# A change to a kernel

A Trainium2 kernel in raw Bass. Each change is traced through the code before it is run; then its result is given, and at the end why.

## The inputs

From the reference program:

~~~python
kernel_name = 'mk_adaln_d4_jaxref_r8_5e1dcc'
~~~

The reference program's inputs, by name, type and shape:

~~~text
L0_attn_hidden_states: float32 [4, 512, 256]
L0_attn_conv_w: float32 [8192, 1, 4]
L0_attn_w_qkv: float32 [256, 8192]
L0_attn_w_z: float32 [256, 4096]
L0_attn_w_b: float32 [256, 32]
L0_attn_w_a: float32 [256, 32]
L0_attn_w_out: float32 [4096, 256]
L0_attn_dt_bias: float32 [32]
L0_attn_A_log: float32 [32]
L0_attn_norm_w: float32 [128]
L0_ffn_gate_w: float32 [16, 256]
L0_ffn_w1: bfloat16 [16, 176, 256]
L0_ffn_w2: bfloat16 [16, 256, 176]
L0_ffn_w3: bfloat16 [16, 176, 256]
L0_ffn_sw1: bfloat16 [352, 256]
L0_ffn_sw2: bfloat16 [256, 352]
L0_ffn_sw3: bfloat16 [352, 256]
L0_c: float32 [4, 256]
L0_wmod: float32 [256, 1536]
L1_attn_wq: float32 [256, 3072]
L1_attn_wkv_a: float32 [256, 128]
L1_attn_kv_norm_w: float32 [64]
L1_attn_wkv_b: float32 [64, 4096]
L1_attn_wo: float32 [2048, 256]
L1_ffn_wq_gate: int32 [704, 256]
L1_ffn_s_gate: float32 [704]
L1_ffn_wq_up: int32 [704, 256]
L1_ffn_s_up: float32 [704]
L1_ffn_wq_down: int32 [256, 704]
L1_ffn_s_down: float32 [256]
L1_c: float32 [4, 256]
L1_wmod: float32 [256, 1536]
L2_attn_Wq_w: float32 [256, 256]
L2_attn_Wq_b: float32 [256]
L2_attn_Wo_w: float32 [256, 256]
L2_attn_Wo_b: float32 [256]
L2_attn_rms_w: float32 [256]
L2_ffn_select_weight: float32 [8, 256, 8]
L2_ffn_select_mean_diff: float32 [8, 256]
L2_ffn_imp_center: float32 [8]
L2_ffn_imp_slope: float32 [8]
L2_ffn_lora_update: float32 [8, 256, 8]
L2_ffn_lora_degen: float32 [8, 256, 8]
L2_ffn_bias_w: float32 [8, 256]
L2_ffn_debias_w: float32 [8, 256]
L2_c: float32 [4, 256]
L2_wmod: float32 [256, 1536]
L3_attn_Wq: float32 [256, 256]
L3_attn_Wk: float32 [256, 256]
L3_attn_Wv: float32 [256, 256]
L3_attn_Wo: float32 [256, 256]
L3_ffn_W1: float32 [1024, 256]
L3_ffn_W2: float32 [256, 1024]
L3_ffn_W3: float32 [1024, 256]
L3_c: float32 [4, 256]
L3_wmod: float32 [256, 1536]
~~~

## The kernel

This version passes the check below. Parts that the changes do not touch are left out, as marked.

~~~python
from contextlib import ExitStack
import numpy as np
import concourse.bass as bass
from concourse import mybir
ALU = mybir.AluOpType
ACT = mybir.ActivationFunctionType
AX_X = mybir.AxisListType.X
F32 = mybir.dt.float32
BF16 = mybir.dt.bfloat16
I32 = mybir.dt.int32
P = 128
NB, S, D = 4, 512, 256
# ... lines 13 to 35 left out
def mask_bc(mask, k):
    return mask.unsqueeze(1).to_broadcast([mask.shape[0], k, mask.shape[1]])
# ... lines 38 to 59 left out
class Core:
    def __init__(self, nc, ctx, dram):
# ... lines 62 to 71 left out
        self.neglt = sb("mask_neglt", [P, P])
# ... lines 73 to 81 left out
        self.bank = [ctx.enter_context(nc.psum_tensor(f"bank{i}", [P, 512], F32)) for i in range(8)]
def opening(k):
    nc, d = k.nc, k.dram
    with Phase(nc, "mod") as ph:
# ... lines 86 to 98 left out
        with nc.Block() as block:
            @block.sync
            def _(sp):
# ... lines 102 to 107 left out
                for i, m in enumerate((k.ident, k.le, k.gt, k.neglt, k.causal, k.blockneg)):
# ... lines 109 to 119 left out
            def _(act):
                act.wait_ge(c_in, 16 * LAYERS)
                act.activation(cT[:, :, :, :], cT[:, :, :, :], ACT.Silu).then_inc(silu, 1)
                for l in range(LAYERS):
                    act.wait_ge(gates, l + 1)
                    act.activation(raw[rows(l), :], k.bank[1][rows(l), :], ACT.Copy, scale=4.0).then_inc(raw_s, 1)
# ... lines 126 to 165 left out
def layernorm(k, layer, half, loads=None, fill=None):
    nc = k.nc
    NT = NB * NC
# ... lines 169 to 227 left out
def add_gated(dve, k, half, b, banks, tmp, tmp_s, out_s, n0):
    for i in range(2):
        g = k.gate[:, half, b, :] if isinstance(b, int) else k.gate[:, half, bass.ds(b, 1), :].rearrange("p o d -> p (o d)")
        dve.tensor_tensor(tmp[:, i, :, :], banks[i][:, :].rearrange("p (t d) -> p t d", t=2), mask_bc(g, 2),
# ... lines 232 to 356 left out
HEADS = range(RPH)
# ... lines 358 to 366 left out
    return sum(s % NC > 1 for s in range(t + 1))
def delta_pipeline(k, ph, gates, rates):
    nc, d = k.nc, k.dram
    sb, sem = ph.sb, ph.sem
    wkq = sb("w_kq", [P, KD, 2 * DH])
    wvz = sb("w_vz", [P, KD, 2 * RPH * DH])
    ckq = sb("conv_kq", [P, 2, TAPS])
    cv = sb("conv_v", [P, RPH, TAPS])
    wo = sb("wo", [P, RPH, D])
    wob = sb("wo_gated", [P, RPH, NB, D])
    nw = sb("norm_w", [P, 1])
    kq = sb("kq", [P, 2, 2, NB, S])
    vr = sb("v", [P, RPH, NB, S])
    zs = sb("zs", [P, 2, NB, RPH, DH])
    kt = sb("k_tok", [P, 2, NC - 1, NB, DH])
    cg = sb("cur_gates", [P, 2, RPH, 5, NC, NB])
    ss = sb("ss", [P, 2, 2, NC, NB])
    sse = sb("sse", [P, 2, 2, NC, NB])
    rec = sb("rec", [P, 2, 2, NC, NB])
    vsc = sb("vscale", [P, 2, NC, NB])
    fh = sb("fh", [P, 2, NC, NB])
    f2 = sb("f2", [P, 2, NC, NB])
    R = sb("R", [P, 2, RPH, NC, NB])
    RU = sb("RU", [P, 2, RPH, NC, NB])
    nG = sb("nG", [P, 2, RPH, NC, NB])
    kkm = sb("kkm", [P, NB, P])
    qkm = sb("qkm", [P, NB, P])
    ms = sb("ms", [P, RPH, NB])
    rho = sb("rho", [P, 3, RPH, NB])
    per = lambda name: [sb(f"{name}{j}", [P, NB, P]) for j in HEADS]
    inj, et, vs, ttb = per("inj"), per("et"), per("vs"), per("ttb")
    pto, x0, zz, ww, yy, St = per("pto"), per("x0"), per("zz"), per("ww"), per("yy"), per("S")
    ar = [sb(f"rates{j}", [P, NB * P]) for j in HEADS]
# ... lines 400 to 406 stand in the diff
        v_et v_u v_t v_w v_t0 v_x0 v_u2 v_qs v_o v_y v_s p_y2 p_in p_nt p_pt p_sd""".split()
    hs = [{n: sem(f"{n}{j}") for n in names} for j in HEADS]
    bank = k.bank
    b4 = lambda i: bank[i][:, :].rearrange("p (b n) -> p b n", b=NB)
    Q_BANK, S_BANK, PJ_A, PJ_B, R_BANK = (0, 7), (1, 2), 3, 4, (5, 6)
    halves = (slice(0, HALF), slice(HALF, P))
    LO, HI = halves
    TS, CT, EYE = (3, 0, 2, 0, 2, 0), 1, 3
    MOVED = (slice(1, 4, 2), slice(0, 2), slice(1, 3), slice(0, 2))
    T_AT = (1, 0, 1, 0, 0)
    def power(i, j):
        return c0[j] if i == 0 else c_odd[j] if i % 2 else c_even[j]
    def target(j, p):
        return halves[p if j == 0 else 1 - p]
    rec_chunk = lambda t: (t - 1) % NC
    rec_par = lambda t: (t // NC - (t % NC == 0)) % 2
    next_chunk = lambda t: (t + 1) % NC
    next_par = lambda t: ((t + 1) // NC) % 2
    order = lambda t: max(t, 0)
    key = lambda par, c, b: kq[:, par, 1, b, c * P:(c + 1) * P]
    query = lambda par, c, b: kq[:, par, 0, b, c * P:(c + 1) * P]
    def count(q, n):
        return ITEMS * q + n if q >= 0 else n - V_ITEMS
    def turned(q, n):
        return 2 * NC * max(q, 0) + n
    def raw(q, n):
        if n < V_ITEMS:
            return vr[:, n // NB, n % NB, :]
        return kq[:, (q + 1) % 2, 1 if n < V_ITEMS + K_ITEMS else 0, n % NB, :]
    def taps(n):
        if n < V_ITEMS:
            return cv[:, n // NB, :]
        return ckq[:, 1 if n < V_ITEMS + K_ITEMS else 0, :]
# ... lines 440 to 445 left out
    def each(pe, out_bank, lhs, rhs):
        for b in range(NB):
            last = pe.matmul(bank[out_bank][:, b * P:(b + 1) * P], lhs(b), rhs(b), start=True, stop=True)
        return last
# ... lines 450 to 453 left out
    def project(pe, q, n):
        N = count(q, n)
        if n == 0:
            after(pe, s["v_cv"], N)
            after(pe, s["vz_in"], 32 * q)
        elif n == 1:
            after(pe, s["a_sq"], 2 * NC * q)
# ... lines 461 to 463 left out
            pe.wait_ge(s["v_cv"], N)
        if n == V_ITEMS:
            after(pe, s["kq_in"], 32 * q)
        w = wvz[:, :, n // NB * DH:(n // NB + 1) * DH] if n < V_ITEMS else \
            wkq[:, :, DH:2 * DH] if n < V_ITEMS + K_ITEMS else wkq[:, :, 0:DH]
        for kk in range(KD):
            last = pe.matmul(pj_bank(n), w[:, kk, :], k.hT[:, kk, n % NB, :], start=(kk == 0), stop=(kk == KD - 1))
        last.then_inc(s["t_pj"], 1)
    def project_z(pe, q, m):
        if m == 0:
            pe.wait_ge(s["v_cv"], count(q, V_ITEMS))
        elif m == 4:
            pe.wait_ge(s["a_sq"], turned(q, NC))
        else:
            pe.wait_ge(s["a_z"], 2 * NC * q + m)
        for i in range(2):
            for kk in range(KD):
                last = pe.matmul(bank[PJ_B][:, i * D:(i + 1) * D],
                                 k.hT[:, kk, 2 * (m % 2) + i, m // 2 * P:(m // 2 + 1) * P],
                                 wvz[:, kk, RPH * DH:], start=(kk == 0), stop=(kk == KD - 1))
        last.then_inc(s["t_zp"], 1)
    def turn_kq(pe, q, n):
        if n == 0:
            after(pe, s["a_z"], 2 * NC * q + 4)
            pe.wait_ge(s["a_si"], count(q, V_ITEMS + K_ITEMS))
        if n == NC:
            after(pe, s["a_z"], 2 * NC * q + 8)
            pe.wait_ge(s["a_si"], count(q, ITEMS))
        after(pe, s["a_sq"], turned(q, n) if n % NC or q < 0 else 0)
        f = key if n < NC else query
        each_turned(pe, PJ_B, lambda b: f((q + 1) % 2, n % NC, b)).then_inc(s["t_kq"], 1)
    def rec_free(pe, t, j):
        if t >= 0 and t % NC:
# ... lines 497 to 510 stand in the diff
            after(pe, hs[j]["a_u12"], t)
            for b in range(NB):
                for p in halves:
                    last = pe.matmul(pow_bank(j)[p, b, :], c0[j][p, b, :], turn[j][p, EYE, b, :], start=True, stop=True)
            last.then_inc(hs[j]["t_flip"], 1)
    def next_power(pe, t, i):
        for j in HEADS:
            pe.wait_ge(hs[j]["a_ct"], 5 * t + i + 1)
            after(pe, hs[j]["a_c"], 4 * t + i if i else 0)
        for b in range(NB):
            for p in range(2):
                for j in HEADS:
                    last = pe.matmul(pow_bank(j)[target(j, p), b, :], turn[j][halves[p], CT, b, :], power(i, j)[halves[p], b, :],
                                     start=True, stop=True)
        last.then_inc(s["t_c"], 1)
    def next_turned(pe, t, i):
        for j in HEADS:
            if i:
                pe.wait_ge(hs[j]["v_t"], 5 * t + i)
            else:
                after(pe, hs[j]["a_xs"], t)
        for b in range(NB):
            for p in range(2):
                for j in HEADS:
                    if i < 4:
                        out, moved = turn_bank(j)[target(j, p), b, :, :], turn[j][halves[p], MOVED[i], b, :]
                    else:
                        out, moved = turn_bank(j)[target(j, p), b, T_AT[i], :], turn[j][halves[p], TS[i], b, :]
                    last = pe.matmul(out, power(i, j)[halves[p], b, :], moved, start=True, stop=True)
        last.then_inc(s["t_q"], 1)
    def inverse(pe, t):
        for j in HEADS:
            pe.wait_ge(hs[j]["v_w"], t + 1)
# ... lines 544 to 548 left out
        last.then_inc(s["t_t11"], 1)
# ... lines 550 to 554 left out
        last.then_inc(s["t_inv"], 1)
    def corner_left(pe, t):
# ... lines 557 to 561 left out
        last.then_inc(s["t_xs"], 1)
    def corner(pe, t):
# ... lines 564 to 568 left out
        last.then_inc(s["t_u12"], 1)
    def v_turn(pe, t, j):
        c = rec_chunk(t)
        if c == 0:
            pe.wait_ge(s["a_si"], count(t // NC, V_ITEMS))
        after(pe, s["v_acc"], t)
        each_turned(pe, R_BANK[j], lambda b: vr[:, j, b, c * P:(c + 1) * P]).then_inc(hs[j]["t_vt"], 1)
    def ks(pe, t, j):
        par, c = rec_par(t), rec_chunk(t)
        pe.wait_ge(hs[j]["a_vs"], t + 1)
        after(pe, hs[j]["v_s"], open_chunks(t - 1))
        each(pe, R_BANK[j], lambda b: key(par, c, b), lambda b: St[j][:, b, :]).then_inc(hs[j]["t_ks"], 1)
    def z_prod(pe, t, j):
        h, c = hs[j], rec_chunk(t)
        if c:
            pe.wait_ge(h["v_x0"], carried(t))
        else:
            pe.wait_ge(h["a_vs"], t + 1)
        after(pe, h["a_u12"], t)
        src = x0[j] if c else vs[j]
        each(pe, R_BANK[j], lambda b: ttb[j][:, b, :], lambda b: src[:, b, :]).then_inc(h["t_z"], 1)
    def qs(pe, t, j):
        par, c = rec_par(t), rec_chunk(t)
        pe.wait_ge(hs[j]["a_zs"], t + 1)
        each(pe, R_BANK[j], lambda b: query(par, c, b), lambda b: St[j][:, b, :]).then_inc(hs[j]["t_qs"], 1)
    def pu(pe, t, j):
        h = hs[j]
        pe.wait_ge(h["a_zs"], t + 1)
        if rec_chunk(t):
            pe.wait_ge(h["v_qs"], carried(t))
        after(pe, h["p_pt"], t)
        each(pe, R_BANK[j], lambda b: pto[j][:, b, :], lambda b: zz[j][:, b, :]).then_inc(h["t_pu"], 1)
    def ku(pe, t, j):
        h, par, c = hs[j], rec_par(t), rec_chunk(t)
        pe.wait_ge(h["v_u2"], open_chunks(t))
        if c:
            pe.wait_ge(h["v_o"], carried(t))
        else:
            pe.wait_ge(h["v_y"], t + 1)
        each(pe, R_BANK[j], lambda b: kt[:, par, c, b, :], lambda b: x0[j][:, b, :]).then_inc(h["t_ku"], 1)
    def y_turn(pe, t, j, more=True):
# ... lines 610 to 616 stand in the diff
        for i in HEADS: pe.wait_ge(hs[i]["a_yt"], t + 1)
        if c == 0:
            pe.wait_ge(s["p_wb"], t // NC + 1)
        for b in range(NB):
            last = pe.matmul(bank[R_BANK[b // 2]][:, (b % 2) * D:(b % 2 + 1) * D], ww[j][:, b, :],
                             wob[:, j, b, :], start=(j == 0 and b % 2 == 0), stop=(j == RPH - 1 and b % 2 == 1),
                             skip_group_check=True)
        if j == RPH - 1:
            last.then_inc(s["t_wo"], 1)
    def tensor_stage(pe, t):
        q, a = t // NC, t % NC
        old = rec_chunk(t) > 0
        flip(pe, t)
        if a == 0: project(pe, q, 0)
        if a == 1: project_z(pe, q, 0)
        if a == 2: project(pe, q, 12)
        if a == 3: project_z(pe, q, 6)
        for j in HEADS: v_turn(pe, t, j)
        next_power(pe, t, 0)
        next_turned(pe, t, 0)
        if old:
            for j in HEADS: ks(pe, t, j)
        if a == 0: project(pe, q, 1)
        if a == 1: project(pe, q, 8)
        if a == 2: project(pe, q, 13)
        if a == 3: project_z(pe, q, 7)
        next_power(pe, t, 1)
        next_turned(pe, t, 1)
        for j in HEADS: z_prod(pe, t, j)
        if a == 0: project(pe, q, 2)
        if a == 1: project_z(pe, q, 1)
        if a == 2: turn_kq(pe, q, 0)
        if a == 3: turn_kq(pe, q, 4)
        next_power(pe, t, 2)
        next_turned(pe, t, 2)
        if old:
            for j in HEADS: qs(pe, t, j)
        if a == 0: project(pe, q, 3)
        if a == 1: project(pe, q, 9)
        if a == 2: project(pe, q, 14)
        if a == 3: turn_kq(pe, q, 5)
        next_power(pe, t, 3)
        next_turned(pe, t, 3)
        for j in HEADS: pu(pe, t, j)
        if a == 0: project(pe, q, 4)
        if a == 1:
            project_z(pe, q, 2)
            project(pe, q, 10)
        if a == 2:
            turn_kq(pe, q, 1)
            project(pe, q, 15)
        if a == 3: turn_kq(pe, q, 6)
        next_power(pe, t, 4)
        next_turned(pe, t, 4)
        if a:
            for j in HEADS: ku(pe, t, j)
        if a == 0:
            project(pe, q, 5)
            project(pe, q, 6)
        if a == 1: project_z(pe, q, 3)
        if a == 2:
            turn_kq(pe, q, 2)
# ... lines 679 to 686 stand in the diff
        for j in HEADS: y_turn(pe, t, j)
        if a == 0: project(pe, q, 7)
        if a == 2: project_z(pe, q, 5)
        corner(pe, t)
        for j in HEADS: w_out(pe, t, j)
    def tap(act, q, n):
        N = count(q, n)
        act.wait_ge(s["t_pj"], N + 1)
        if n % NB == 0 and n < V_ITEMS:
            act.wait_ge(hs[n // NB]["t_vt"], NC * q + 1)
        if n == V_ITEMS and q >= 0:
            for j in HEADS: act.wait_ge(hs[j]["t_ks"], carried(NC * q))
        if n == V_ITEMS + K_ITEMS and q >= 0:
            for j in HEADS: act.wait_ge(hs[j]["t_qs"], carried(NC * q))
        act.activation(raw(q, n), pj_bank(n), ACT.Copy, scale=taps(n)[:, TAPS - 1:TAPS]).then_inc(s["a_pj"], 1)
    def silu(act, q, n):
        N = count(q, n)
        act.wait_ge(s["v_cv"], N + 1)
        act.activation(raw(q, n), raw(q, n), ACT.Silu).then_inc(s["a_si"], 1)
    def silu_z(act, q, m):
        act.wait_ge(s["t_zp"], 2 * NC * q + m + 1)
        for j in HEADS: after(act, hs[j]["v_y"], NC * q + m // 2)
        out = zs[:, m // 2 % 2, 2 * (m % 2):2 * (m % 2) + 2, :, :].rearrange("p b j n -> p (b j n)")
        act.activation(out, bank[PJ_B][:, :], ACT.Silu).then_inc(s["a_z"], 1)
    def squares(act, q, n):
        par, N = (q + 1) % 2, turned(q, n)
        act.wait_ge(s["t_kq"], N + 1)
        if n < NC - 1:
            act.activation(kt[:, par, n, :, :], b4(PJ_B), ACT.Copy)
        if q >= 0:
            act.wait_ge(s["t_wo"], NC * q + (2 if n < NC else 3))
        after(act, s["v_ss"], N - 1)
        act.activation(ww[n % 2][:, :, :], b4(PJ_B), ACT.Square).then_inc(s["a_sq"], 1)
    def v_scaled(act, t, j):
        h, par, c = hs[j], rec_par(t), rec_chunk(t)
        act.wait_ge(h["t_vt"], t + 1)
        if c == 0:
            after(act, s["p_vec"], t // NC)
        after(act, h["t_z"], t)
        after(act, h["v_x0"], carried(t - 1))
        for b in range(NB):
            last = act.activation(vs[j][:, b, :], bank[R_BANK[j]][:, b * P:(b + 1) * P], ACT.Copy,
                                  scale=vsc[:, par, c, b:b + 1])
        last.then_inc(h["a_vs"], 1)
    def turned_start(act, t, j):
        act.wait_ge(hs[j]["t_flip"], t + 1)
        act.activation(turn[j][:, CT, :, :], pow_bank(j), ACT.Copy).then_inc(hs[j]["a_ct"], 1)
    def keep_power(act, t, i, j):
        act.wait_ge(s["t_c"], 5 * t + i + 1)
        act.activation(power(i + 1, j)[:, :, :], pow_bank(j), ACT.Copy).then_inc(hs[j]["a_c"], 1)
    def keep_turned(act, t, i, j):
        act.wait_ge(s["t_q"], 5 * t + i + 1)
        act.activation(turn[j][:, CT, :, :], turn_bank(j)[:, :, 1 - T_AT[i], :], ACT.Copy).then_inc(hs[j]["a_ct"], 1)
    def first_block(act, t, j):
        act.wait_ge(s["t_t11"], t + 1)
        act.activation(c_even[j][LO, :, :], turn_bank(j)[LO, :, 0, :], ACT.Copy).then_inc(hs[j]["a_t11"], 1)
    def diagonal(act, t, j):
        act.wait_ge(s["t_inv"], t + 1)
        act.wait_ge(hs[j]["t_z"], t + 1)
        for half in halves:
            last = act.activation(ttb[j][half, :, half], pow_bank(j)[half, :, :], ACT.Copy)
        last.then_inc(hs[j]["a_inv"], 1)
    def left_copy(act, t, j):
        act.wait_ge(s["t_xs"], t + 1)
        act.activation(off[j][HI, :, :], turn_bank(j)[HI, :, 0, :], ACT.Copy).then_inc(hs[j]["a_xs"], 1)
    def corner_copy(act, t, j):
# ... lines 753 to 761 stand in the diff
        after(act, h["t_pu"], t)
        after(act, h["v_u2"], open_chunks(t - 1))
        act.activation(zz[j][:, :, :], b4(R_BANK[j]), ACT.Copy).then_inc(h["a_zs"], 1)
    def mean_sq(act, t, j):
        h = hs[j]
        act.wait_ge(h["v_y"], t + 1)
        after(act, s["p_rho"], t)
        for b in range(NB):
            last = act.activation(zz[j][:, b, :], yy[j][:, b, :], ACT.Square, accum_out=ms[:, j, b:b + 1])
        last.then_inc(h["a_ms"], 1)
    def y_copy(act, t, j):
        q, a = t // NC, t % NC
        act.wait_ge(hs[j]["t_yt"], t + 1)
        if a > 1:
            act.wait_ge(s["v_ss"], turned(q, NC if a == 2 else 2 * NC))
        act.activation(ww[j][:, :, :], b4(R_BANK[j]), ACT.Copy).then_inc(hs[j]["a_yt"], 1)
    def scalar_stage(act, t):
        q, a = t // NC, t % NC
        for j in HEADS: turned_start(act, t, j)
        for j in HEADS: v_scaled(act, t, j)
        if a == 0: tap(act, q, 0)
        if a == 1: silu_z(act, q, 0)
        if a == 2: tap(act, q, 12)
        if a == 3: silu_z(act, q, 6)
        for j in HEADS: keep_power(act, t, 0, j)
        for j in HEADS: keep_turned(act, t, 0, j)
        if a == 0: tap(act, q, 1)
        if a == 1: tap(act, q, 8)
        if a == 2: tap(act, q, 13)
        if a == 3: silu_z(act, q, 7)
        for j in HEADS: keep_power(act, t, 1, j)
        for j in HEADS: keep_turned(act, t, 1, j)
        for j in HEADS: z_copy(act, t, j)
# ... lines 795 to 858 left out
    def convolve(dve, q, n):
        N = count(q, n)
        dve.wait_ge(s["a_pj"], N + 1)
        for i in range(1, TAPS):
            if i > 1:
                dve.wait_ge(s["v_cs"], 2 * N + i - 1)
            y = raw(q, n)[:, i:S]
            dve.scalar_tensor_tensor(y, pj_bank(n)[:, 0:S - i], taps(n)[:, TAPS - 1 - i:TAPS - i], y,
                                     ALU.mult, ALU.add).then_inc(s["v_cs" if i < TAPS - 1 else "v_cv"], 1)
    def norms(dve, q, n):
        N = turned(q, n)
        dve.wait_ge(s["a_sq"], N + 1)
        dve.tensor_reduce(ss[:, (q + 1) % 2, n // NC, n % NC, :], ww[n % 2][:, :, :], AX_X, ALU.add).then_inc(s["v_ss"], 1)
    def key_vectors(dve, q):
        par, n = (q + 1) % 2, max(q, 0)
        dve.wait_ge(s["v_ss"], turned(q, NC))
        dve.tensor_scalar(sse[:, par, 0, :, :], ss[:, par, 0, :, :], 1.0e-6, None, ALU.add).then_inc(s["v_sse"], 1)
        dve.wait_ge(s["v_sse"], 2 * n + 1)
        dve.reciprocal(rec[:, par, 0, :, :], sse[:, par, 0, :, :]).then_inc(s["v_vec"], 1)
        dve.wait_ge(s["v_vec"], 7 * n + 1)
        dve.wait_ge(s["p_cg"], n + 1)
        for j in HEADS:
            dve.tensor_tensor(R[:, par, j, :, :], cg[:, par, j, 1, :, :], rec[:, par, 0, :, :], ALU.mult).then_inc(s["v_vec"], 1)
            dve.tensor_scalar(nG[:, par, j, :, :], cg[:, par, j, 2, :, :], -1.0, None, ALU.mult).then_inc(s["v_vec"], 1)
        dve.wait_ge(s["v_vec"], 7 * n + 5)
        for j in HEADS:
            dve.tensor_tensor(RU[:, par, j, :, :], R[:, par, j, :, :], cg[:, par, j, 3, :, :], ALU.mult).then_inc(s["v_vec"], 1)
    def query_vectors(dve, q):
        par, n = (q + 1) % 2, max(q, 0)
        dve.wait_ge(s["v_ss"], turned(q, 2 * NC))
        dve.tensor_scalar(sse[:, par, 1, :, :], ss[:, par, 1, :, :], 1.0e-6, None, ALU.add).then_inc(s["v_sse"], 1)
        dve.wait_ge(s["v_sse"], 2 * n + 2)
        dve.reciprocal(rec[:, par, 1, :, :], sse[:, par, 1, :, :]).then_inc(s["v_q"], 1)
        dve.wait_ge(s["v_q"], 2 * n + 1)
        dve.tensor_scalar(f2[:, par, :, :], rec[:, par, 1, :, :], 1.0 / (DH * DH), None, ALU.mult).then_inc(s["v_q"], 1)
    def scaled_out(dve, q):
        dve.wait_ge(s["wo_in"], 16 * (q + 1))
        dve.tensor_scalar(wo[:, :, :], wo[:, :, :], nw[:, 0:1], None, ALU.mult).then_inc(s["v_wo"], 1)
# ... lines 897 to 903 stand in the diff
        dve.wait_ge(h["p_in"], order(t) + 1)
        after(dve, h["p_nt"], t + 1)
        after(dve, h["p_pt"], t + 1)
        dve.tensor_tensor_scan(et[j][:, :, :].rearrange("p b n -> p (b n)"), ar[j][:, :],
                               inj[j][:, :, :].rearrange("p b n -> p (b n)"), 0.0, ALU.mult, ALU.add)\
            .then_inc(h["v_et"], 1)
    def start_power(dve, t, j):
        h = hs[j]
        dve.wait_ge(h["v_et"], order(t) + 1)
        dve.wait_ge(s["v_kk"], order(t) + 1)
        after(dve, s["t_q"], 5 * t + 1)
        for half in halves:
            last = dve.tensor_tensor(c0[j][half, :, :], kkm[half, :, half], et[j][half, :, half], ALU.mult)
        last.then_inc(h["v_u"], 1)
    def grow(dve, t, i, j):
        h = hs[j]
        dve.wait_ge(s["t_q"], 5 * t + i + 1)
        if i < 4:
            dve.wait_ge(h["a_ct"], 5 * t + i + 2)
        old, new, add = turn[j][:, TS[i], :, :], turn[j][:, TS[i + 1], :, :], turn_bank(j)[:, :, T_AT[i], :]
        if i == 0 or j == 0:
            last = dve.tensor_tensor(new, old, add, ALU.add)
        else:
            for p in range(2):
                last = dve.tensor_tensor(new[halves[1 - p]], old[halves[p]], add[halves[1 - p]], ALU.add)
        last.then_inc(h["v_t"], 1)
    def last_factor(dve, t, j):
        dve.wait_ge(s["t_c"], 5 * t + 5)
        dve.tensor_tensor(c_odd[j][:, :, :], pow_bank(j), turn[j][:, EYE, :, :], ALU.add).then_inc(hs[j]["v_w"], 1)
    def rhs(dve, t, j):
        h, par, c = hs[j], rec_par(t), rec_chunk(t)
        dve.wait_ge(h["t_ks"], carried(t))
        after(dve, h["t_ku"], open_chunks(t - 1))
        dve.tensor_tensor(x0[j][:, :, :], b4(R_BANK[j]), row_bc(nG[:, par, j, c, :], P), ALU.mult).then_inc(h["v_t0"], 1)
# ... lines 938 to 941 left out
        h, par, c = hs[j], rec_par(t), rec_chunk(t)
# ... lines 943 to 945 left out
    def q_state(dve, t, j):
        h, par, c = hs[j], rec_par(t), rec_chunk(t)
        dve.wait_ge(h["t_qs"], carried(t))
        after(dve, h["t_yt"], t)
        dve.tensor_tensor(yy[j][:, :, :], b4(R_BANK[j]), row_bc(cg[:, par, j, 2, c, :], P), ALU.mult).then_inc(h["v_qs"], 1)
    def output(dve, t, j):
# ... lines 952 to 954 left out
        if c != NC - 1:
            dve.wait_ge(s["a_z"], 2 * NC * (t // NC) + 2 * c + 2)
        else:
            after(dve, s["a_z"], 2 * NC * (t // NC))
        if c:
            dve.wait_ge(h["v_qs"], carried(t))
            dve.tensor_tensor(yy[j][:, :, :], yy[j][:, :, :], b4(R_BANK[j]), ALU.add).then_inc(h["v_o"], 1)
            dve.wait_ge(h["v_o"], carried(t))
            dve.tensor_tensor(yy[j][:, :, :], yy[j][:, :, :], z, ALU.mult).then_inc(h["v_y"], 1)
        else:
            after(dve, h["t_yt"], t)
            dve.tensor_tensor(yy[j][:, :, :], b4(R_BANK[j]), z, ALU.mult).then_inc(h["v_y"], 1)
    def state(dve, t, j):
        h, c = hs[j], rec_chunk(t)
        dve.wait_ge(h["t_ku"], open_chunks(t))
        if c:
            dve.wait_ge(h["p_sd"], inner_chunks(t))
            dve.tensor_tensor(St[j][:, :, :], St[j][:, :, :], b4(R_BANK[j]), ALU.add).then_inc(h["v_s"], 1)
        else:
            after(dve, h["t_qs"], carried(t))
            dve.tensor_copy(St[j][:, :, :], b4(R_BANK[j])).then_inc(h["v_s"], 1)
    def collect(dve, t):
        c = rec_chunk(t)
        dve.wait_ge(s["t_wo"], t + 1)
        for i in range(2):
            x = k.x[:, 2 * i:2 * i + 2, c, :]
            last = dve.tensor_tensor(x, x, bank[R_BANK[i]][:, :].rearrange("p (b n) -> p b n", b=2), ALU.add)
# ... lines 982 to 1035 left out
        par = (q + 1) % 2
# ... lines 1037 to 1039 left out
    def injected(pool, t, j):
        after(pool, hs[j]["v_et"], t)
        if next_chunk(t) == 0:
            pool.wait_ge(s["v_vec"], 7 * (max(t // NC, 0) + 1))
        pool.tensor_tensor(inj[j][:, :, :], mask_bc(k.ident[:, :], NB), row_bc(R[:, next_par(t), j, next_chunk(t), :], P),
                           ALU.mult).then_inc(hs[j]["p_in"], 1)
    def off_diagonal(pool, t, j):
        h = hs[j]
        after(pool, h["v_et"], t)
        after(pool, s["v_kk"], t)
        after(pool, s["t_xs"], t)
        pool.tensor_tensor(off[j][LO, :, :], kkm[LO, :, HI], et[j][LO, :, HI], ALU.mult).then_inc(h["p_nt"], 1)
    def scores(pool, t, j):
        h = hs[j]
        after(pool, s["a_qk"], t)
        after(pool, h["v_et"], t)
        pool.wait_ge(h["t_pu"], t + 1)
        pool.tensor_tensor(pto[j][:, :, :], qkm[:, :, :], et[j][:, :, :], ALU.mult).then_inc(h["p_pt"], 1)
    def faded(pool, t, j):
        h, par, c = hs[j], rec_par(t), rec_chunk(t)
# ... lines 1060 to 1063 left out
    def rms(pool, t):
        par, c = rec_par(t), rec_chunk(t)
# ... lines 1066 to 1069 left out
        pool.tensor_tensor(rho[:, 0, :, :], ms[:, :, :], mask_bc(f2[:, par, c, :], RPH), ALU.mult).then_inc(s["p_r"], 1)
# ... lines 1071 to 1076 left out
        pool.tensor_tensor(rho[:, 2, :, :], rho[:, 1, :, :], mask_bc(fh[:, par, c, :], RPH), ALU.mult).then_inc(s["p_rho"], 1)
# ... lines 1078 to 1084 left out
        par, n = (q + 1) % 2, max(q, 0)
# ... lines 1086 to 1088 left out
        par, n = (q + 1) % 2, max(q, 0)
# ... lines 1090 to 1095 left out
    def gated_out(pool, q):
        pool.wait_ge(s["v_wo"], q + 1)
        pool.wait_ge(s["t_wo"], NC * q + 1)
        for j in HEADS:
            last = pool.tensor_tensor(wob[:, j, :, :], mask_bc(wo[:, j, :], NB), k.gate[:, 0, :, :], ALU.mult)
# ... lines 1101 to 1106 left out
        for j in HEADS: injected(pool, t, j)
        if a == 3: value_scale(pool, q)
        for j in HEADS: off_diagonal(pool, t, j)
        if inner:
            for j in HEADS: faded(pool, t, j)
        for j in HEADS: scores(pool, t, j)
        rms(pool, t)
        for j in HEADS: normed(pool, t, j)
        if a == 3: query_scale(pool, q)
    zeroed = (*ttb, *pto, *x0, *zz, *ww, *yy, *vs, *St, *et, zs, wob, vsc, fh, f2, nG, cg, rec, vr)
    with nc.Block() as block:
        @block.sync
        def _(sp):
            sp.dma_start(wkq[:, :, :], d["L0_wkq"][0]).then_inc(s["kq_in"], 16)
            sp.dma_start(ckq[:, :, :], d["L0_ckq"][0]).then_inc(s["kq_in"], 16)
            sp.dma_start(wvz[:, :, :], d["L0_wvz"][0]).then_inc(s["vz_in"], 16)
            sp.dma_start(cv[:, :, :], d["L0_cv"][0]).then_inc(s["vz_in"], 16)
            sp.dma_start(nw[:, :], d["L0_attn_norm_w"].unsqueeze(1)).then_inc(s["vz_in"], 16)
            for j in HEADS:
                sp.dma_start(turn[j][:, EYE, :, :], d["idstack"]).then_inc(s["vz_in"], 16)
            for j in HEADS:
                sp.dma_start(ar[j][:, :], rates[0, j, 0].partition_broadcast(P)).then_inc(hs[j]["ar_in"], 16)
            sp.wait_ge(s["t_pj"], K_ITEMS + Q_ITEMS)
            sp.wait_ge(s["v_cv"], K_ITEMS + Q_ITEMS)
            sp.dma_start(wkq[:, :, :], d["L0_wkq"][1]).then_inc(s["kq_in"], 16)
            sp.dma_start(ckq[:, :, :], d["L0_ckq"][1]).then_inc(s["kq_in"], 16)
            sp.wait_ge(s["vz_in"], 16 * 5)
            sp.wait_ge(s["kq_in"], 16 * 4)
            for j in HEADS: sp.wait_ge(hs[j]["ar_in"], 16)
        @block.tensor
        def _(pe):
            pe.wait_ge(s["kq_in"], 32)
            for n in range(V_ITEMS, ITEMS):
# ... lines 1140 to 1147 stand in the diff
            for n in range(V_ITEMS, ITEMS):
                tap(act, -1, n)
                silu(act, -1, n)
            act.wait_ge(s["init_s"], len(zeroed))
            for n in range(2 * NC):
                squares(act, -1, n)
            qk_copy(act, -1)
        @block.vector
        def _(dve):
            for n in range(V_ITEMS, ITEMS):
                convolve(dve, -1, n)
            for n in range(2 * NC):
                norms(dve, -1, n)
            dve.wait_ge(s["init_s"], len(zeroed))
            key_vectors(dve, -1)
            query_vectors(dve, -1)
            for j in HEADS: decay(dve, -1, j)
            kk_mask(dve, -1)
            for j in HEADS: start_power(dve, -1, j)
        @block.gpsimd
        def _(pool):
            for v in zeroed:
                pool.memset(v[tuple([slice(None)] * len(v.shape))], 0.0).then_inc(s["init_s"], 1)
            pool.memset(kq[:, 1, :, :, S - P:], 0.0)
            pool.memset(gates[:, KH * RPH:, :, :, :], 0.0)
            pool.wait_ge(s["init_s"], len(zeroed))
            next_gates(pool, -1, 0)
            for j in HEADS: injected(pool, -1, j)
            value_scale(pool, -1)
            query_scale(pool, -1)
    ph.clear()
    with nc.Fori(0, KH - ROUND + 1, ROUND) as kh:
        with nc.Block() as block:
            @block.sync
            def _(sp):
                for t in range(STAGES):
                    q, a = t // NC, t % NC
                    for j in HEADS:
                        after(sp, hs[j]["v_et"], t)
                        kn = kh + (t + 1) // NC
                        sp.dma_start(ar[j][:, :], rates[bass.ds(kn, 1), j, next_chunk(t)].rearrange("o n -> (o n)")
                                     .partition_broadcast(P)).then_inc(hs[j]["ar_in"], 16)
                    if a == 0:
                        after(sp, s["p_wb"], q)
                        sp.dma_start(wo[:, :, :], d["L0_wo"][bass.ds(kh + q, 1)].rearrange("o p j n -> p (o j) n"))\
                            .then_inc(s["wo_in"], 16)
                    if a == 2:
                        sp.wait_ge(s["t_pj"], count(q, ITEMS))
                        sp.wait_ge(s["v_cv"], count(q, ITEMS))
                        sp.dma_start(wkq[:, :, :], d["L0_wkq"][bass.ds(kh + (q + 2), 1)].rearrange("o p k n -> p (o k) n"))\
                            .then_inc(s["kq_in"], 16)
                        sp.dma_start(ckq[:, :, :], d["L0_ckq"][bass.ds(kh + (q + 2), 1)].rearrange("o p g t -> p (o g) t"))\
                            .then_inc(s["kq_in"], 16)
                    if a == 3:
                        sp.wait_ge(s["t_zp"], 2 * NC * (q + 1))
                        sp.dma_start(wvz[:, :, :], d["L0_wvz"][bass.ds(kh + (q + 1), 1)].rearrange("o p k n -> p (o k) n"))\
                            .then_inc(s["vz_in"], 16)
                        sp.dma_start(cv[:, :, :], d["L0_cv"][bass.ds(kh + (q + 1), 1)].rearrange("o p g t -> p (o g) t"))\
                            .then_inc(s["vz_in"], 16)
                for j in HEADS: sp.wait_ge(hs[j]["ar_in"], 16 * STAGES)
                sp.wait_ge(s["wo_in"], 16 * ROUND)
                sp.wait_ge(s["kq_in"], 32 * ROUND)
                sp.wait_ge(s["vz_in"], 32 * ROUND)
# ... lines 1211 to 1259 left out
        bank = k.bank
# ... lines 1261 to 1311 left out
def expert_mlp(k, tag, tiles, up, shares, w2):
    nc = k.nc
    LAG = 2
    with Phase(nc, tag) as ph:
# ... lines 1316 to 1324 left out
        bank = k.bank
        every = NB * tiles
        slot = lambda n: parts[:, n % (LAG + 1)]
        with nc.Block() as block:
# ... lines 1329 to 1351 left out
            def _(act):
                def high(n):
                    act.wait_ge(hid_s, n + 1)
                    after(act, down_s, n - LAG)
                    act.activation(slot(n)[:, 0, :], hid[:, n % 2, :], ACT.Copy).then_inc(high_s, 1)
                def middle(n):
                    act.wait_ge(rest_s, n + 1)
                    act.activation(slot(n)[:, 1, :], rest[:, n % 2, :], ACT.Copy).then_inc(mid_s, 1)
# ... lines 1360 to 1398 left out
def experts(k):
    nc, d = k.nc, k.dram
    NT = NB * NC
    E = EXPERTS
    with Phase(nc, "moe") as ph:
# ... lines 1404 to 1408 left out
        with Phase(nc, "route") as p2:
# ... lines 1410 to 1413 left out
            key = p2.sb("key", [P, NT, 8])
# ... lines 1415 to 1433 left out
            with nc.Block() as block:
# ... lines 1435 to 1452 left out
                def _(act):
# ... lines 1454 to 1456 left out
                    act.activation(idb[:, :], k.ident[:, :], ACT.Copy).then_inc(cst, 1)
                    for i in range(2):
                        act.activation(part(0, i), hv(i), ACT.Copy).then_inc(hi_s, 1)
                    for i in range(2):
                        act.wait_ge(r_s, i + 1)
                        act.activation(part(1, i), rest[:, 0, :, :], ACT.Copy).then_inc(mid_s, 1)
                    for i in range(2):
                        act.wait_ge(turned, i + 1)
                        act.activation(shT[:, 2 * i:2 * i + 2, :].rearrange("p b n -> p (b n)"), bankb(i), ACT.Copy)\
                            .then_inc(kept, 1)
                @block.gpsimd
                def _(pool):
                    pool.memset(key[:, :, :], -1.0).then_inc(zero, 1)
# ... lines 1470 to 1473 left out
                def _(dve):
# ... lines 1475 to 1479 left out
                    dve.tensor_copy(key[:, :, 0:2], m8[:, :, 0:2]).then_inc(keys, 1)
# ... lines 1481 to 1484 left out
                    for t in range(NT):
                        dve.match_replace(mr[:, t, :], key[:, t, :], sc[:, t, :], -2.0).then_inc(mark, 1)
# ... lines 1487 to 1527 left out
def quantised_mlp(k):
    nc, d = k.nc, k.dram
    with Phase(nc, "qmlp") as ph:
# ... lines 1531 to 1543 left out
        with nc.Block() as block:
            @block.vector
            def _(dve):
# ... lines 1547 to 1551 left out
                dve.tensor_tensor(dw[:, :, :], dw[:, :, :], mask_bc(sd[:, :], NH1), ALU.mult).then_inc(made, 1)
        ph.clear()
        gated_mlp(k, "qmlp_run", NH1, float_up(k, w), dw, silu_scale=su[:, 0, :], up_scale=su[:, 1, :])
def hadamard_mlp(k):
    nc, d = k.nc, k.dram
    with Phase(nc, "hmlp") as ph:
        w = ph.sb("w", [P, KD, 2, HID3])
        dw = ph.sb("dw", [P, NH3, D])
        with Phase(nc, "fwht") as p2:
# ... lines 1561 to 1568 left out
            with nc.Block() as block:
# ... lines 1570 to 1594 left out
                def _(act):
                    for i in range(NH3 // 2):
                        act.wait_ge(turned, i + 1)
                        act.activation(dw[:, 2 * i:2 * i + 2, :].rearrange("p m n -> p (m n)"), k.bank[i][:, :], ACT.Copy,
# ... lines 1599 to 1601 left out
def attend(k, tag, heads, group, qT, kT, values, oT, blocks=None):
    nc = k.nc
    with Phase(nc, tag) as ph:
# ... lines 1605 to 1619 left out
        bank = k.bank
        wide = 2 * P // group if group > 2 else P // group
        own = P // group
        order = [g * group + i for g in range(heads // group)
# ... lines 1624 to 1626 left out
        with nc.Block() as block:
            @block.tensor
            def _(pe):
                def scores(h, t):
                    n = NC * h + t
                    head = order[h]
# ... lines 1633 to 1644 left out
                def weigh_pair(h):
# ... lines 1646 to 1649 left out
                    for j in range(NC):
                        for i in (h, h + 1):
                            head = order[i]
# ... lines 1653 to 1733 left out
            def _(act):
# ... lines 1735 to 1744 left out
                def keep(h, t):
# ... lines 1746 to 1748 left out
                    act.activation(pt[:, h % 4, 0:t + 1, t * P:(t + 1) * P],
                                   bank[4 + t % 2][:, 0:keys(t)].rearrange("p (j n) -> p j n", n=P), ACT.Copy).then_inc(kept, 1)
                for h in range(heads + 3):
# ... lines 1752 to 1756 left out
                    if h >= 3 and (h - 1) % group == 0:
                        g = (h - 1) // group - 1
                        act.wait_ge(summed, group // 2 * (g + 1))
                        act.activation(oT[:, g, :], bank[6 + g % 2][:, :], ACT.Copy).then_inc(out, 1)
# ... lines 1761 to 1789 left out
def latent_attention(k):
    nc, d = k.nc, k.dram
    HG = 2
    with Phase(nc, "mla") as ph:
# ... lines 1794 to 1800 left out
        with Phase(nc, "absorb") as p2:
# ... lines 1802 to 1812 left out
            with nc.Block() as block:
# ... lines 1814 to 1830 left out
                def _(act):
                    for i in range(4):
                        act.wait_ge(q_s, i + 1)
                        for kk in range(KD):
                            last = act.activation(wA[:, kk, 4 * i:4 * i + 4, 0:RANK],
                                                  k.bank[i][:, kk * 4 * RANK:(kk + 1) * 4 * RANK].rearrange("p (h n) -> p h n", h=4),
                                                  ACT.Copy)
                        last.then_inc(kept, 1)
                    for i in range(4):
                        act.wait_ge(v_s, i + 1)
                        act.activation(wvo[:, 2 * i:2 * i + 2, :].rearrange("p g n -> p (g n)"), k.bank[4 + i][:, :], ACT.Copy)\
# ... lines 1842 to 1861 left out
        with nc.Fori(0, NB) as b:
            with Phase(nc, "mla_prep") as p2:
                names = "ht kv raw sq sse rs nrm nw rot rots lat kt ktt vps qa qx qn qs qc qd".split()
                s = {n: p2.sem(n) for n in names}
                with nc.Block() as block:
# ... lines 1867 to 1893 left out
                    def _(act):
                        act.wait_ge(s["kv"], 1)
                        act.activation(raw[:, :, :].rearrange("p t n -> p (t n)"), k.bank[0][:, :], ACT.Copy).then_inc(s["raw"], 1)
# ... lines 1897 to 1901 left out
                        for h in range(H1):
                            act.wait_ge(s["qa"], h + 1)
                            act.activation(q[0:RANK, h, :], k.bank[2 + h % 4][0:RANK, :], ACT.Copy, scale=SC).then_inc(s["qn"], 1)
                        act.wait_ge(s["kt"], 1)
                        act.activation(kT[:, :], k.bank[1][:, :], ACT.Copy).then_inc(s["ktt"], 1)
                        act.wait_ge(s["lat"], 1)
                        for i in range(2):
                            act.activation(vp[:, i, :, i * RANK:(i + 1) * RANK], kv[:, :, 0:RANK], ACT.Copy).then_inc(s["vps"], 1)
# ... lines 1910 to 1927 left out
                    def _(dve):
# ... lines 1929 to 1931 left out
                        for h in range(H1):
                            if h == 2:
# ... lines 1934 to 1937 left out
                                dve.tensor_tensor(kv[:, :, 0:RANK], kv[:, :, 0:RANK], mask_bc(nw[:, :], NC), ALU.mult)\
# ... lines 1939 to 1951 left out
def head_values(act, vp, src, done):
    n = P // DK2
    for t in range(NC):
        for g in range(KD):
            dst = vp[:, t, g * n * P:g * n * P + n * (P + DK2)].rearrange("p (h n) -> p h n", h=n)[:, :, 0:DK2]
            last = act.activation(dst, src(t, g).rearrange("p (h n) -> p h n", h=n), ACT.Copy)
# ... lines 1958 to 1964 left out
def rotary_prep(k, w, keys, values):
    nc, d = k.nc, k.dram
    G = P // DK2
    with Phase(nc, "rot_prep") as ph:
# ... lines 1969 to 1981 left out
        bank = k.bank
        with nc.Block() as block:
# ... lines 1984 to 2028 left out
            def _(act):
                for s in range(NB + 1):
                    if s < NB:
                        for i in range(2):
# ... lines 2033 to 2035 left out
                            act.activation(htok[:, s % 2, 2 * i:2 * i + 2, :].rearrange("p t d -> p (t d)"), bank[i][:, :],
                                           ACT.Copy).then_inc(tok, 1)
# ... lines 2038 to 2042 left out
                    if s > 0:
                        b = s - 1
                        for kk in range(KD):
                            act.wait_ge(xt, KD * b + kk + 1)
                            after(act, qp, 2 * KD * (b - 1))
                            act.activation(xnT[:, b % 2, kk, :], bank[2 + kk][:, :], ACT.Copy, scale=w["rms"][:, kk:kk + 1])\
# ... lines 2049 to 2055 left out
                        for i in range(2):
                            act.wait_ge(vt, 2 * b + i + 1)
                            act.activation(values[:, b, 2 * i:2 * i + 2, :, 0:DK2].rearrange("p t h n -> p (t h) n"),
                                           bank[2 + i][:, :].rearrange("p (h n) -> p h n", n=DK2), ACT.Copy).then_inc(vts, 1)
            @block.gpsimd
            def _(pool):
                for b in range(NB):
# ... lines 2063 to 2065 left out
                    pool.tensor_tensor(hb[:, b % 2, :, :], htok[:, b % 2, :, :], mask_bc(w["bo"][:, :], NC), ALU.add)\
                        .then_inc(biased, 1)
                    pool.wait_ge(biased, b + 1)
                    pool.tensor_tensor(hb[:, b % 2, :, :], hb[:, b % 2, :, :], mask_bc(k.gate[:, 0, b, :], NC), ALU.mult)\
# ... lines 2070 to 2073 left out
            def _(dve):
                rope = lambda i: mask_bc(w["rope"][:, i, :], KD)
# ... lines 2076 to 2095 left out
def rotary_attend(k, w, keys, values):
    nc = k.nc
    with Phase(nc, "rot_att") as ph:
# ... lines 2099 to 2111 left out
        bank = k.bank
# ... lines 2113 to 2138 left out
        with nc.Block() as block:
# ... lines 2140 to 2234 left out
            def _(dve):
# ... lines 2236 to 2260 left out
                def add_out(b):
                    for i in range(2):
# ... lines 2263 to 2265 left out
                        dve.tensor_tensor(tmp[:, i, :, :], ring(("out", b, i))[:, :].rearrange("p (t d) -> p t d", t=2),
                                          mask_bc(k.gate[:, 0, b, :], 2), ALU.mult).then_inc(gated, 1)
# ... lines 2268 to 2281 left out
            def _(act):
# ... lines 2283 to 2289 left out
                def take(G):
                    act.wait_ge(weighed, G + 1)
                    after(act, back, G - 1)
                    act.activation(raw[:, G % 2, :], bank[7][:, :], ACT.Copy).then_inc(taken, 1)
                def keep_out(b):
                    after(act, projected, 2 * b)
                    for kk in range(KD):
                        act.wait_ge(turned_out, KD * b + kk + 1)
                        act.activation(oT[:, kk, :], ring(("kept", b, kk))[:, :], ACT.Copy).then_inc(kept, 1)
# ... lines 2299 to 2344 left out
def block_prepare(k, w, keys, queries, values):
    nc = k.nc
    with Phase(nc, "blk_prep") as ph:
        projected, evicted, vproj, vkept = (ph.sem(n) for n in ("projected", "evicted", "vproj", "vkept"))
        bank = k.bank
        with nc.Block() as block:
# ... lines 2351 to 2381 left out
            def _(act):
                for b in range(NB):
                    for i in range(2):
                        act.wait_ge(vproj, 2 * b + i + 1)
                        act.activation(values[:, b, 2 * i:2 * i + 2, :, :].rearrange("p t h n -> p (t h n)"), bank[i][:, :],
                                       ACT.Copy).then_inc(vkept, 1)
        ph.clear()
def block_attend(k, w, keys, queries, values):
# ... lines 2390 to 2392 left out
    with Phase(nc, "blk_att") as ph:
# ... lines 2394 to 2404 left out
        bank = k.bank
# ... lines 2406 to 2438 left out
        with nc.Block() as block:
# ... lines 2440 to 2531 left out
            def _(dve):
# ... lines 2533 to 2559 left out
                def add_out(b):
                    for i in range(2):
# ... lines 2562 to 2564 left out
                        dve.tensor_tensor(tmp[:, i, :, :], ring(("out", b, i))[:, :].rearrange("p (t d) -> p t d", t=2),
                                          mask_bc(k.gate[:, 0, b, :], 2), ALU.mult).then_inc(gated, 1)
# ... lines 2567 to 2580 left out
            def _(act):
# ... lines 2582 to 2589 left out
                def take(G):
                    act.wait_ge(summed, G + 1)
                    after(act, shared, G - HPG + 1)
                    act.activation(sums[:, G % HPG, :], bank[7][:, :], ACT.Copy).then_inc(taken, 1)
# ... lines 2594 to 2642 left out
def low_rank_update(k):
    nc, d = k.nc, k.dram
    N, R = LN_N, LN_N * LN_S
    with Phase(nc, "lora") as ph:
# ... lines 2647 to 2662 left out
        key = ph.sb("key", [P, NC, 8])
# ... lines 2664 to 2677 left out
        with nc.Block() as block:
            @block.vector
            def _(dve):
                dve.memset(neg[:, :], -1.0).then_inc(made, 1)
                dve.memset(key[:, :, :], -1.0).then_inc(made, 1)
# ... lines 2683 to 2689 left out
        with nc.Fori(0, NB) as b:
            with Phase(nc, "lora_run") as p2:
                s = {n: p2.sem(n) for n in names}
                pr_bank = k.bank[2][:, :].rearrange("p (t n) -> p t n", t=NC)
                with nc.Block() as block:
# ... lines 2695 to 2719 left out
                    def _(act):
                        for i in range(2):
                            act.wait_ge(s["tk"], i + 1)
                            act.activation(htok[:, 2 * i:2 * i + 2, :].rearrange("p t d -> p (t d)"), k.bank[i][:, :], ACT.Copy)\
# ... lines 2724 to 2735 left out
                        act.activation(bT[:, :, :].rearrange("p t n -> p (t n)"), k.bank[3][:, :], ACT.Copy).then_inc(s["btc"], 1)
                    @block.vector
                    def _(dve):
                        dve.tensor_copy(ht[:, :, :], seq(k.hT, b)).then_inc(s["ht"], 1)
                        for t in range(NC):
                            dve.wait_ge(s["tok"], t // 2 + 1)
                            after(dve, s["nn"], t - 1)
                            dve.tensor_tensor(diff[:, t % 2, :, :], mask_bc(htok[:, t, :], N), mb[:, :, :], ALU.subtract)\
# ... lines 2744 to 2752 left out
                        dve.tensor_tensor(sc[:, :, :], sc[:, :, :], mask_bc(sl[:, 1, :], NC), ALU.subtract).then_inc(s["st"], 1)
                        dve.wait_ge(s["st"], 2)
                        dve.tensor_tensor(sc[:, :, :], sc[:, :, :], mask_bc(sl[:, 0, :], NC), ALU.mult).then_inc(s["st"], 2)
# ... lines 2756 to 2759 left out
                        dve.tensor_copy(key[:, :, 0:1], m8[:, :, 0:1]).then_inc(s["keys"], 1)
                        dve.wait_ge(s["keys"], 1)
                        for t in range(NC):
                            dve.match_replace(mr[:, t, :], key[:, t, :], gt[:, t, :], -2.0).then_inc(s["mark"], 1)
# ... lines 2764 to 2932 left out
~~~

## The check

Each version is built for the chip and then run in the instruction-level simulator with its race detector on. The run must end, and the outputs must be finite and agree with the reference within bounds. A version can fail by a data race, a semaphore race, a deadlock, NaN or inf, wrong values, a read of memory that it has not written, or a refusal by the build. The simulator fills memory that was never written with NaN and refuses most reads of bytes that still belong to an earlier tile.

## Change 1, to the kernel above

~~~diff
--- before.py
+++ after.py
@@ -400,7 +400,7 @@
     small = lambda name: [sb(f"{name}{j}", [P, NB, HALF]) for j in HEADS]
     c0, c_odd, c_even, off = small("c0"), small("c_odd"), small("c_even"), small("off")
     turn = [sb(f"turned{j}", [P, 4, NB, HALF]) for j in HEADS]
-    names = """vz_in kq_in wo_in init_s t_pj t_zp t_kq t_c t_q t_inv t_t11 t_xs t_u12 t_kk t_qk t_wo a_pj a_si a_z a_sq
+    names = """vz_in kq_in wo_in init_s t_pj t_zp t_kq t_c t_q t_inv t_t11 t_xs t_u12 t_kk t_wo a_pj a_si a_z a_sq
         a_qk v_cs v_cv v_ss v_sse v_vec v_q v_wo v_kk v_acc p_cg p_vec p_fs p_fh p_wb p_r p_rho""".split()
     s = {n: sem(n) for n in names}
     names = """ar_in t_flip t_vt t_ks t_z t_qs t_pu t_ku t_yt a_ct a_c a_inv a_t11 a_xs a_u12 a_vs a_zs a_ms a_yt
@@ -497,14 +497,15 @@
             pe.wait_ge(hs[j]["v_s"], open_chunks(t))
         elif t >= 0:
             pe.wait_ge(hs[j]["v_o"], carried(t))
-    def kk_prod(pe, t):
-        rec_free(pe, t, 0)
+    def pair_bank(i):
+        return bank[R_BANK[i]][:, :].rearrange("p (b a n) -> p b a n", b=2, a=2)
+    def kk_qk_prod(pe, t):
+        for j in HEADS: rec_free(pe, t, j)
         par, c = next_par(t), next_chunk(t)
-        each(pe, R_BANK[0], lambda b: key(par, c, b), lambda b: key(par, c, b)).then_inc(s["t_kk"], 1)
-    def qk_prod(pe, t):
-        rec_free(pe, t, 1)
-        par, c = next_par(t), next_chunk(t)
-        each(pe, R_BANK[1], lambda b: key(par, c, b), lambda b: query(par, c, b)).then_inc(s["t_qk"], 1)
+        for b in range(NB):
+            last = pe.matmul(pair_bank(b // 2)[:, b % 2, :, :], key(par, c, b), kq[:, par, :, b, c * P:(c + 1) * P],
+                             start=True, stop=True)
+        last.then_inc(s["t_kk"], 1)
     def flip(pe, t):
         for j in HEADS:
             after(pe, hs[j]["v_u"], t)
@@ -610,7 +611,7 @@
         h = hs[j]
         pe.wait_ge(h["p_y2"], t + 1)
         if more:
-            pe.wait_ge(s["a_qk"] if j else s["v_kk"], t + 1)
+            pe.wait_ge(s["a_qk"], t + 1)
         each_turned(pe, R_BANK[j], lambda b: yy[j][:, b, :]).then_inc(h["t_yt"], 1)
     def w_out(pe, t, j):
         c = rec_chunk(t)
@@ -679,8 +680,7 @@
             turn_kq(pe, q, 3)
         if a == 3: turn_kq(pe, q, 7)
         inverse(pe, t)
-        kk_prod(pe, t)
-        qk_prod(pe, t)
+        kk_qk_prod(pe, t)
         if a == 1: project(pe, q, 11)
         if a == 2: project_z(pe, q, 4)
         corner_left(pe, t)
@@ -753,9 +753,11 @@
         act.wait_ge(s["t_u12"], t + 1)
         act.activation(ttb[j][LO, :, HI], pow_bank(j)[LO, :, :], ACT.Copy).then_inc(hs[j]["a_u12"], 1)
     def qk_copy(act, t):
-        act.wait_ge(s["t_qk"], order(t) + 1)
+        act.wait_ge(s["v_kk"], order(t) + 1)
         for j in HEADS: after(act, hs[j]["p_pt"], t + 1)
-        act.activation(qkm[:, :, :], b4(R_BANK[1]), ACT.Copy).then_inc(s["a_qk"], 1)
+        for i in range(2):
+            last = act.activation(qkm[:, 2 * i:2 * i + 2, :], pair_bank(i)[:, :, 0, :], ACT.Copy)
+        last.then_inc(s["a_qk"], 1)
     def z_copy(act, t, j):
         h = hs[j]
         act.wait_ge(h["t_z"], t + 1)
@@ -897,7 +899,9 @@
     def kk_mask(dve, t):
         dve.wait_ge(s["t_kk"], order(t) + 1)
         for j in HEADS: after(dve, hs[j]["p_nt"], t + 1)
-        dve.tensor_tensor(kkm[:, :, :], b4(R_BANK[0]), mask_bc(k.neglt[:, :], NB), ALU.mult).then_inc(s["v_kk"], 1)
+        for i in range(2):
+            last = dve.tensor_tensor(kkm[:, 2 * i:2 * i + 2, :], pair_bank(i)[:, :, 1, :], mask_bc(k.neglt[:, :], 2), ALU.mult)
+        last.then_inc(s["v_kk"], 1)
     def decay(dve, t, j):
         h = hs[j]
         dve.wait_ge(h["ar_in"], 16 * (order(t) + 1))
@@ -1140,8 +1144,7 @@
                 project(pe, -1, n)
             for n in range(2 * NC):
                 turn_kq(pe, -1, n)
-            kk_prod(pe, -1)
-            qk_prod(pe, -1)
+            kk_qk_prod(pe, -1)
         @block.scalar
         def _(act):
             act.wait_ge(s["kq_in"], 32)
~~~

### Trace

1. Hunks in order.
 - Names: `t_qk` leaves the semaphore list.
 - Products: `kk_prod` and `qk_prod` become `kk_qk_prod`, four matmuls of two products each into banks 5 and 6 through `pair_bank`, with one increment of `t_kk`.
 - `y_turn`: both heads wait on `a_qk`, where head 0 waited on `v_kk`.
 - `tensor_stage` and the prologue: one call replaces two.
 - `qk_copy`: waits on `v_kk` and makes two ScalarE reads, one per bank.
 - `kk_mask`: two VectorE reads, one per bank.

2. Shapes of the new matmul. `pair_bank(i)` views a [128, 512] bank as [128, b=2, a=2, n=128]. For b=0 the output is `pair_bank(0)[:, 0, :, :]`, columns 0..255 of bank 5. b=1 gives columns 256..511 of bank 5, b=2 gives columns 0..255 of bank 6, and b=3 gives 256..511 of bank 6. The moving operand `kq[:, par, :, b, c * P:(c + 1) * P]` is [128, 2, 128], 256 columns with two free dimensions. The Trainium skill's PSUM page limits one matmul output to one bank, 512 fp32; 256 columns lie inside one bank each time. The partition dimension is dim 0 for every operand. Legal.

3. Which half holds which product? `query` reads index 0 of the third axis of `kq` and `key` reads index 1. So a=0 holds key-transposed times query and a=1 holds key-transposed times key. `qk_copy` reads `pair_bank(i)[:, :, 0, :]` and `kk_mask` reads `pair_bank(i)[:, :, 1, :]`. Both agree with the old operands (`lhs` was `key` in both). Destinations `2 * i:2 * i + 2` are batches 0,1 for bank 5 and 2,3 for bank 6, matching `b // 2` and `b % 2`. The mask `mask_bc(k.neglt[:, :], 2)` is [128, 2, 128], equal to the other operands, and only one VectorE input is in PSUM.

4. Does the second `start=True` in bank 5 damage the first result? By the same PSUM page, the flag clears the written-bits over the bank but leaves the data. Batch 0's 256 columns are complete after a single matmul and nothing accumulates onto them later. The data survives.

5. May PE overwrite banks 5 and 6 at this point? Head 0 owned bank 5 and head 1 bank 6, and each product now spreads over both. `for j in HEADS: rec_free(pe, t, j)` takes both waits before the first matmul. At t=1 they are `v_s >= open_chunks(1)` for both heads, so `state`'s reads of both banks have ended. `ku` had itself waited on `v_y` or `v_o`, so `output`'s reads ended earlier. At t=4, t % NC is 0, no `ku` runs, and `v_o >= carried(4)` covers `output`, the last reader. At t=-1 neither wait applies; the prologue's printed PE work uses the projection banks and `PJ_B`, not 5 or 6.

6. Readers against each other. VectorE and ScalarE now both read banks 5 and 6, at disjoint columns. The skill says reads by two engines of one bank and quadrant collide even at disjoint columns. Are they ordered? `kk_mask` waits `t_kk`, and its second instruction raises `v_kk`; `qk_copy` waits `s["v_kk"]` at `order(t) + 1` before either copy. VectorE's queue is strict FIFO, and the increment sits on the later instruction, so both reads precede ScalarE. The values also reach ScalarE ordered after PE, through `t_kk` then `v_kk`.

7. The next writer of the banks is `y_turn`. Head 0 writes bank 5, which `qk_copy` and `kk_mask` both read. It waits `pe.wait_ge(s["a_qk"], t + 1)`. `a_qk` rises on the second ScalarE copy, whose predecessor waited for `v_kk`. So one wait covers both readers of both banks. Had head 0 kept `v_kk`, ScalarE's read of bank 5 would have been open; the hunk closes that. `collect` reads the banks only after `t_wo`, later still.

8. Counts. One prologue call gives `t_kk`=1, `v_kk`=1, `a_qk`=1. `ph.clear()` follows the block, so the loop starts again from 0: at t=0 `kk_mask` waits `t_kk >= 1` and `qk_copy` waits `v_kk >= 1`; at t=5 both wait for 6, and `y_turn` waits `a_qk >= 6`. Each stage adds one to each semaphore. The first instructions of the pairs carry no increment. A wait on `t_qk` in left-out lines would be a missing key; the printed uses are all removed.

9. Overwrites of the SBUF results. `kkm` is rewritten after `p_nt` reaches t+1 for both heads; its other reader, `start_power`, is covered through `v_u`, which PE's `flip` waits for, and `t_q`, which VectorE waits for in `grow`. `qkm` is rewritten after `p_pt` reaches t+1. Neither wait has changed. For `kq`, the merged reads use the same chunk as before; all 128 columns of key and query have passed `a_si` by the `turn_kq` waits before chunk 0 of a new parity is read.

10. Is there a cycle? The new edge is VectorE `kk_mask` before ScalarE `qk_copy`. In the prologue ScalarE runs taps, silus and squares, then `qk_copy`. VectorE runs `norms`, `key_vectors`, `query_vectors`, `decay`, then `kk_mask`. Everything VectorE needs from ScalarE is issued before `qk_copy`. Pool's `injected(-1)` needs `v_vec`, raised before `decay`. No cycle there.

11. In the loop, `kk_mask(t)` needs `t_kk` and `p_nt >= t+1`. `off_diagonal(t)` needs only counts of t, the previous stage's work. If `decay` stands before `kk_mask`, it needs `p_pt >= t+1`; `scores(t)` needs `a_qk >= t` and `t_pu >= t+1`, both available before this stage's `qk_copy`. `qk_copy` itself already needs `p_pt`.

12. Two more edges can deadlock only through order: `kk_mask` placed between the two heads' `state` calls, or head 0's `y_copy` placed ahead of `qk_copy` on ScalarE. The tails of the scalar and vector stages are left out, so those orders cannot be read. The printed calls go by `for j in HEADS`, which makes a split between heads improbable.

13. Weighing. Layout, counts, bank ordering and overwrites all close. The riskiest new access is ScalarE's read of banks that VectorE also reads; it is closed by `act.wait_ge(s["v_kk"], order(t) + 1)`, and the following write by `pe.wait_ge(s["a_qk"], t + 1)`. What remains is a possible deadlock from unseen stage order. The forecast is a pass.

Verdict before the run: it passes the check (chance of passing: 86 in 100).

### Result

The version passed the check. It also gave the right result on a Trainium2 chip.

## Why change 1 passed

A near version failed with a data race:

~~~text
PsumBankConflict: PSUM bank conflict (core 0): DVE READ(bank5) and the earlier Activation READ(bank5) both use PSUM bank 5, partitions 0-31, and nothing orders them: the earlier instruction is Activation instruction #48 and engine DVE is only synchronized with Activation instructions through #47.
Prior Instruction I-737 : ACT Activation wait:S[dh_t_kk]>=1 out=[dt.float32@dh_qkm_set:[[512, 128], [1, 256]]] in=[dt.float32@bank5_set:[[512, 128], [256, 2], [1, 128]], 0, 1, 0] func=ActivationFunctionType.Copy 
[cut]
~~~

From that version to this one:

~~~diff
--- before.py
+++ after.py
@@ -612,5 +612,4 @@
         pe.wait_ge(h["p_y2"], t + 1)
         if more:
-            pe.wait_ge(s["v_kk"], t + 1)
             pe.wait_ge(s["a_qk"], t + 1)
         each_turned(pe, R_BANK[j], lambda b: yy[j][:, b, :]).then_inc(h["t_yt"], 1)
@@ -755,5 +754,5 @@
         act.activation(ttb[j][LO, :, HI], pow_bank(j)[LO, :, :], ACT.Copy).then_inc(hs[j]["a_u12"], 1)
     def qk_copy(act, t):
-        act.wait_ge(s["t_kk"], order(t) + 1)
+        act.wait_ge(s["v_kk"], order(t) + 1)
         for j in HEADS: after(act, hs[j]["p_pt"], t + 1)
         for i in range(2):
~~~

The layout change puts both products into banks 5 and 6: `pair_bank(i)[:, :, 0, :]` is read by ScalarE in `qk_copy`, and `pair_bank(i)[:, :, 1, :]` by VectorE in `kk_mask`. The columns are disjoint, but the PSUM skill page says that two engines on one bank and 32-partition quadrant collide even when both read, so disjoint columns do not help.

The line that keeps it right is `act.wait_ge(s["v_kk"], order(t) + 1)`. `last.then_inc(s["v_kk"], 1)` sits on the second of the two `kk_mask` instructions, so ScalarE starts only after VectorE has left both banks; `kk_mask` itself waits on `t_kk`, which also orders the copy after the matmuls.

The near version waited on `s["t_kk"]` there instead. Both readers were then released by the same matmul increment, with nothing between them. The message shows this: I-737 carries `wait:S[dh_t_kk]>=1`, reads `bank5_set` with `[256, 2], [1, 128]` and writes `dh_qkm_set`, and DVE's read of bank 5 is synchronised with Activation only through #47 while I-737, ScalarE's read, is Activation instruction #48. The DVE instruction is not printed; likely it is `kk_mask`'s read of bank 5.

The chip gave the right result for this version. The near version on a chip is not run; the skill page predicts a collision error and wrong reads if the two overlap.

The trace in hindsight. The forecast was right. Step 6 decided it: it asked whether the two readers of banks 5 and 6 are ordered and closed that with `s["v_kk"]` at `order(t) + 1`, exactly the line the near version lacked. The recounts hold: 256 columns per matmul, two per bank; prologue counts of 1; a wait for 6 at t=5. Steps 11 and 12 leaned on left-out stage tails: where `decay`, `kk_mask`, `state`, `qk_copy` and `y_copy` stand. Step 12's "improbable" was a guess; the passing run settles that no such deadlock exists. Step 8's left-out uses of `t_qk` are settled by the build.

To carry over. When a change packs two results that different engines read into one PSUM bank, check that a semaphore orders the two reads against each other, since a shared wait on the producing matmul does not and disjoint columns do not help.
